# A change to a kernel

A Trainium2 kernel in raw Bass. Each change is traced through the code before it is run; then its result is given, and at the end why.

## The inputs

From the reference program:

~~~python
kernel_name = 'mk_lm_tower_d4_tok_ids256_r4_7a4506'
~~~

The reference program's inputs, by name, type and shape:

~~~text
x: int32 [64, 256]
itok_BS_0_255: int32 [64, 256]
itok_BS_0_511: int32 [64, 256]
itok_BS_0_127: int32 [64, 256]
itok_BS_0_63: int32 [64, 256]
itok_BS_0_3: int32 [64, 256]
L0_tok_E_et: float32 [64, 16]
L0_tok_E_fc: float32 [64, 16]
L0_tok_E_sc: float32 [128, 16]
L0_tok_E_of: float32 [128, 16]
L0_tok_E_tt: float32 [64, 16]
L0_tok_E_rc: float32 [4, 16]
L0_tok_W: float32 [64, 96]
L0_tok_b: float32 [64]
L0_tok_gamma: float32 [64]
L0_tok_beta: float32 [64]
L0_attn_Wq: float32 [64, 64]
L0_attn_Wk: float32 [64, 64]
L0_ffn_gamma: float32 [64]
L0_ffn_beta: float32 [64]
L0_ffn_Wr: float32 [64, 8]
L0_ffn_br: float32 [8]
L0_ffn_W1: float32 [8, 64, 128]
L0_ffn_b1: float32 [8, 128]
L0_ffn_W2: float32 [8, 128, 64]
L0_ffn_b2: float32 [8, 64]
L1_attn_w_qkv: float32 [64, 192]
L1_attn_b_qkv: float32 [192]
L1_attn_w_proj: float32 [64, 64]
L1_attn_b_proj: float32 [64]
L1_ffn_Wr: float32 [64, 8]
L1_ffn_br: float32 [8]
L1_ffn_W1: float32 [8, 64, 128]
L1_ffn_b1: float32 [8, 128]
L1_ffn_W2: float32 [8, 128, 64]
L1_ffn_b2: float32 [8, 64]
L1_ffn_gamma: float32 [64]
L1_ffn_beta: float32 [64]
L2_attn_WQ: float32 [64, 512]
L2_attn_WK: float32 [64, 512]
L2_attn_WV: float32 [64, 512]
L2_attn_Wout: float32 [512, 64]
L2_attn_bout: float32 [64]
L2_ffn_W_gat: float32 [64, 16]
L2_ffn_att_src: float32 [4, 4]
L2_ffn_att_dst: float32 [4, 4]
L2_ffn_b_gat: float32 [16]
L2_ffn_ln_gamma: float32 [16]
L2_ffn_ln_beta: float32 [16]
L2_ffn_W1: float32 [4, 64, 128]
L2_ffn_b1: float32 [4, 128]
L2_ffn_W2: float32 [4, 128, 64]
L2_ffn_b2: float32 [4, 64]
L2_ffn_edge_index: int32 [2, 262144]
L3_attn_w_qkv: float32 [64, 192]
L3_attn_w_proj: float32 [64, 64]
L3_attn_b_proj: float32 [64]
L3_attn_slopes: float32 [8]
L3_ffn_gate_w: float32 [64, 16]
L3_ffn_gate_b: float32 [16]
L3_ffn_w1: float32 [16, 64, 128]
L3_ffn_w2: float32 [16, 64, 128]
L3_ffn_w3: float32 [16, 128, 64]
~~~

## The kernel

This version passes the check below. Parts that the changes do not touch are left out, as marked.

~~~python
from contextlib import ExitStack
import concourse.bass as bass
from concourse import mybir
F32 = mybir.dt.float32
BF16 = mybir.dt.bfloat16
F16 = mybir.dt.float16
F32R = mybir.dt.float32r
I32 = mybir.dt.int32
ACT = mybir.ActivationFunctionType
ALU = mybir.AluOpType
AX = mybir.AxisListType
ds = bass.ds
P = 128
D = 64
B, S = 64, 256
TOKENS = B * S
TILES = TOKENS // P
TPB = S // P
BIG = 1e30
def bc(ap, axis, n):
    shape = list(ap.shape)
    shape.insert(axis, n)
    return ap.unsqueeze(axis).broadcast_to(shape)
def wait_apart(eng, sem, value, passed):
    eng.wait_ge(sem, value)
    eng.sem_inc(passed, 1)
def chain(eng, sem, i=0, per=0, base=0):
    n = [0]
    def link(ins):
        n[0] += 1
        ins.then_inc(sem, 1)
        eng.wait_ge(sem, base + i * per + n[0])
    link.count = n
# ... lines 34 to 41 left out
    def sb(self, name, shape, dt=F32):
        return self.ctx.enter_context(self.nc.sbuf_tensor(f"{self.name}_{name}", shape, dt))
# ... lines 44 to 72 left out
def embed(nc, g, ids, tables, W, b):
# ... lines 74 to 77 left out
    NG = len(groups)
# ... lines 79 to 84 left out
    with Stage(nc, "embed") as st:
# ... lines 86 to 100 left out
        hot = st.sb("hot", [P, 2, NG, 512], BF16)
# ... lines 102 to 105 left out
        cleared, loaded, own = st.sem("cleared"), st.sem("loaded"), st.sem("vec_own")
# ... lines 107 to 359 left out
def turned_norm(nc, g, name, src, keep=None, doubled=False, constant=False, known=False, again=None):
# ... lines 361 to 560 left out
def top2_steps(nc, v, link, st, L, G, E, hot, tmp):
# ... lines 562 to 565 left out
    diff_ready, exp_ready = st.sem("top2_diff"), st.sem("top2_exp")
# ... lines 567 to 593 left out
def route(nc, g, name, Wr, br, E, ahead):
    with Stage(nc, name) as st:
# ... lines 596 to 604 left out
        hot, tmp = g.X[:, :, 0:E], g.X[:, :, E:2 * E]
# ... lines 606 to 651 left out
    def __init__(self, nc, g, st, E, scratch, tiles=TILES):
# ... lines 653 to 684 left out
    def __init__(self, nc, st, W1, W2, b1=None, b2=None, Wg=None):
# ... lines 686 to 693 left out
        self.loaded, self.cleared, self.picked = st.sem("loaded"), st.sem("cleared"), st.sem("picked")
# ... lines 695 to 724 left out
class ExpertSort:
    def __init__(self, nc, g, st, W1, W2, W3):
# ... lines 727 to 736 left out
        self.weights = nc.dram_tensor("expert_rows", [E * P, 5 * D], F32).ap()
        self.built, self.blank, self.cleared, self.scattered, self.own = (
            st.sem(n) for n in ("rows_built", "blank", "rows_cleared", "scattered", "sort_own"))
        self.collected = st.sem("collected")
        self.fetched = [st.sem(f"fetched{k}") for k in range(SORTED_PARTS)]
# ... lines 742 to 745 left out
    def sync(self, sp):
        W1, W2, W3 = self.sources
        rows = self.weights.rearrange("(e p) f -> e p f", e=self.E)
# ... lines 749 to 773 left out
        vec, t = self.nc.vector, slice(8 * k, 8 * k + 8)
# ... lines 775 to 780 left out
def route_sorted(nc, g, name, Wr, br, sort, ahead):
    E, COUNT, DENSE = sort.E, sort.COUNT, TILES - SORTED
    with Stage(nc, name) as st:
# ... lines 784 to 789 left out
        banks = st.ps("logits", [P, 2, 3 * 512])[:]
# ... lines 791 to 793 left out
        both, below, all_ones = st.sb("both", [P, SORTED, E], BF16), st.sb("below", [P, P], BF16), st.sb("all_ones", [P, P], BF16)
# ... lines 795 to 800 left out
        hot, tmp = (room[:, 2 * n + k * TILES * E:2 * n + (k + 1) * TILES * E].rearrange("p (t e) -> p t e", e=E) for k in range(2))
        at = 2 * n + 2 * TILES * E
        keep = room[:, at:at + n].rearrange("p (e t) -> p e t", e=E)
        prod = room[:, 2 * n:4 * n].rearrange("p (c t e) -> p c t e", c=2, e=E)
# ... lines 805 to 809 left out
        loaded, own, part_full, shifted, exped, made = (
# ... lines 811 to 923 left out
def sorted_experts(nc, g, name, sort):
# ... lines 925 to 928 left out
    with Stage(nc, name) as st:
# ... lines 930 to 945 left out
        with nc.Block() as block:
# ... lines 947 to 970 left out
            def _(pe):
                def turn(j):
# ... lines 973 to 1238 left out
    def sb(name, shape, dt=F32):
        return ctx.enter_context(nc.sbuf_tensor(name, shape, dt))
# ... lines 1241 to 1243 left out
    g.XT = sb("XT", [P, TOKENS])
    g.GT = sb("GT", [P, TOKENS], BF16)
    g.hot_room = nc.alloc_sbuf_tensor_at("hot_room", [P, 5 * 1024], F32R, offset=nc.sbuf_base - 2 * TOKENS + 12 * 1024)
# ... lines 1247 to 1251 left out
def attn0(nc, g, I, pairs):
    scale = D ** -0.5
    halves = [slice(0, D), slice(D, P)]
    W = D + 1
    with Stage(nc, "attx") as kept:
# ... lines 1257 to 1259 left out
        with Stage(nc, "atta") as st:
# ... lines 1261 to 1277 left out
            with nc.Block() as block:
# ... lines 1279 to 1290 left out
                def _(pe):
# ... lines 1292 to 1313 left out
                    def turn(b):
# ... lines 1315 to 1394 left out
def attn2(nc, g, q, I):
    turned_norm(nc, g, "ln_ac", g.H, doubled=True)
    HEADS = 8
# ... lines 1398 to 1401 left out
    with Stage(nc, "attc") as st:
        room = g.X[0:D].rearrange("p t d -> p (t d)").rearrange("p (n c) -> p n c", c=HEADS * D)
        W = {w: room[:, n, :] for n, w in enumerate(("WQ", "WK", "WV"))}
# ... lines 1405 to 1435 left out
        with nc.Block() as block:
# ... lines 1437 to 1463 left out
            def _(pe):
# ... lines 1465 to 1493 left out
                def values(b):
# ... lines 1495 to 1687 left out
def attn1(nc, g, I):
    turned_norm(nc, g, "ln_attb", g.H, constant=True)
    HEADS, DH, NEIGHBOURS = 8, 8, 31
    SETS, GROUPS, ROWS = 2, 4, 32
# ... lines 1692 to 1696 left out
    lanes = [slice(ROWS * c, ROWS * c + ROWS) for c in range(GROUPS)]
    with Stage(nc, "attb") as st:
# ... lines 1699 to 1709 left out
        rows = st.sb("rows", [2 * HEADS, 2, P])
# ... lines 1711 to 1726 left out
        with nc.Block() as block:
            @block.sync
            def _(sp):
# ... lines 1730 to 1740 left out
                for b in range(B):
# ... lines 1742 to 1744 left out
                    for u in range(2):
                        for s in range(SETS):
                            at = (u * SETS + s) * GROUPS
                            sp.dma_start(q[DH:P:ROWS, b % NB, s, u, :], rows[at:at + GROUPS, b % 2, :]).then_inc(rows_in[b % 2], 16)
# ... lines 1749 to 1770 left out
            def _(pe):
# ... lines 1772 to 1783 left out
                def values(b):
# ... lines 1785 to 1852 left out
            def _(act):
# ... lines 1854 to 1865 left out
                def move_out(b):
# ... lines 1867 to 1869 left out
                    nc.scalar.copy(o[:, b % 2], o_p).then_inc(o_moved, 1)
# ... lines 1871 to 1878 left out
            def _(v):
                vec = nc.vector
                link = chain(v, own)
                vec.memset(wp[:], 0.0).then_inc(cleared, 1)
# ... lines 1883 to 1906 left out
                def move_rows(b):
                    if b >= 2:
                        v.wait_ge(rows_in[b % 2], 64 * (b // 2))
                    vec.tensor_copy(rows[:, b % 2, :], rows_p).then_inc(rows_ready, 1)
# ... lines 1911 to 1935 left out
def attn3(nc, g, I):
    turned_norm(nc, g, "ln_attd", g.H, known=True)
    HEADS, DH = 8, 8
    SETS, GROUPS, ROWS = 2, 4, 32
    NB = 4
    halves = [slice(0, D), slice(D, P)]
    lanes = [slice(ROWS * c, ROWS * c + ROWS) for c in range(GROUPS)]
    with Stage(nc, "attd") as st:
        w = st.sb("w", [P, 3 * D])
        both = st.sb("both", [P, 3 * D])
        wide = st.sb("wide", [P, 2, SETS, P])
        wp, bp = st.sb("wp", [P, D]), st.sb("bp", [P, D])
        nslope, mine = st.sb("nslope", [P, HEADS]), st.sb("mine", [P, SETS, GROUPS])
# ... lines 1949 to 1951 left out
        decay, qdec = st.sb("decay", [P, GROUPS, SETS, P]), st.sb("qdec", [P, SETS, P])
# ... lines 1953 to 1972 left out
        with nc.Block() as block:
            @block.sync
            def _(sp):
                for half in halves:
                    sp.dma_start(w[half, :], I["L3_attn_w_qkv"]).then_inc(loaded, 16)
                sp.dma_start(nslope[:], I["L3_attn_slopes"].partition_broadcast(P)).then_inc(loaded, 16)
                sp.dma_start(bp[:], I["L3_attn_b_proj"].partition_broadcast(P)).then_inc(loaded, 16)
                sp.wait_ge(cleared, 1)
# ... lines 1981 to 1985 left out
            def _(pool):
# ... lines 1987 to 1991 left out
                pool.wait_ge(exped, 1)
# ... lines 1993 to 2067 left out
            def _(act):
# ... lines 2069 to 2073 left out
                def move_out(b):
# ... lines 2075 to 2077 left out
                    nc.scalar.copy(oT[:, b % 2], o_p).then_inc(o_moved, 1)
# ... lines 2079 to 2082 left out
                m.then_inc(exped, 1)
                nc.scalar.activation(kdec[:], tmp8[:], ACT.Exp).then_inc(exped, 1)
                for s in range(SETS):
                    m = nc.scalar.activation(qdec[:, s, :], pos[:], ACT.Exp, scale=nslope_p[:, s:s + 1])
                m.then_inc(exped, 1)
# ... lines 2088 to 2093 left out
            def _(v):
                vec = nc.vector
                link = chain(v, own)
                vec.memset(wp[:], 0.0).then_inc(cleared, 1)
# ... lines 2098 to 2115 left out
                vec.reduce_sum(nslope_p[:], mine[:], AX.X).then_inc(tabs, 1)
                v.wait_ge(exped, 3)
                def decays(b):
# ... lines 2119 to 2123 left out
                    vec.tensor_tensor(prob[:, b % 2], r2[:].rearrange("p c (a n) -> p c a n", a=TPB),
                                      bc(decay[:].rearrange("p c s j -> p c (s j)"), 2, TPB), ALU.mult).then_inc(decayed, 1)
# ... lines 2126 to 2162 left out
class PairTable:
    def __init__(self, nc, st, W1, W2):
        self.E = E = W1.shape[0]
        self.W1, self.W2 = W1, W2
        self.table = nc.dram_tensor("expert_pairs", [E * E * P, PAIR], F32).ap()
        self.built = st.sem("pairs_built")
        self.BUILDS = 6 * E
    def sync(self, sp):
        E = self.E
        rows = self.table.rearrange("(a c p) (s f) -> a c p s f", a=E, c=E, s=2)
        for e in range(E):
            for half in range(2):
                d = slice(half * D, half * D + D)
                source = bc(self.W1[e], 1, E)
                sp.dma_start(rows[e, :, d, 0, 0:P].rearrange("c d f -> d c f"), source).then_inc(self.built, 16)
                sp.dma_start(rows[:, e, d, 1, 0:P].rearrange("a d f -> d a f"), source).then_inc(self.built, 16)
            source = bc(self.W2[e], 1, E)
            sp.dma_start(rows[e, :, :, 0, P:P + D].rearrange("c p f -> p c f"), source).then_inc(self.built, 16)
            sp.dma_start(rows[:, e, :, 1, P:P + D].rearrange("a p f -> p a f"), source).then_inc(self.built, 16)
def sequence_experts(nc, g, name, pairs, Wr, br, b1, b2, target, hide):
# ... lines 2183 to 2187 left out
    with Stage(nc, name) as st:
# ... lines 2189 to 2214 left out
        with nc.Block() as block:
            @block.sync
            def _(sp):
                for half in halves:
                    sp.dma_start(w[half, :], Wr).then_inc(loaded, 16)
                sp.dma_start(bias[:], br.partition_broadcast(B)).then_inc(loaded, 16)
# ... lines 2221 to 2287 left out
            def _(act):
                for turn in range(2):
                    act.wait_ge(shifted, turn + 1)
                    nc.scalar.activation(rw[:], rw[:], ACT.Exp).then_inc(exped, 1)
                act.wait_ge(gap_ready, 1)
                nc.scalar.activation(w2e[:], best2[:], ACT.Exp).then_inc(gap_exped, 1)
# ... lines 2294 to 2312 left out
            def _(v):
                vec = nc.vector
                link = chain(v, own)
                def softmax(turn):
                    link(vec.tensor_reduce(mx[:], rw[:], AX.XY, ALU.max))
                    vec.tensor_scalar(rw[:], rw[:], mx[:], None, ALU.subtract).then_inc(shifted, 1)
                    v.wait_ge(exped, turn)
# ... lines 2320 to 2390 left out
class EdgeOrder:
# ... lines 2392 to 2395 left out
        self.plus, self.minus, self.turn = st.sb("plus", [P, 8]), st.sb("minus", [P, 8]), st.sb("turn", [P, 6])
        self.lane_i, self.bits = st.sb("lane_i", [P, 1], I32), st.sb("bits", [P, 1], I32)
# ... lines 2398 to 2426 left out
        self.at = {"vector": 0, "sync": 0}
# ... lines 2428 to 2437 left out
    def load(self, sp, edges):
        rows = edges.rearrange("two (p f) -> two p f", p=P)
        sp.dma_start(self.bufs[0].bitcast(I32), rows[0]).then_inc(self.loaded, 16)
        sp.dma_start(self.other.bitcast(I32), rows[1]).then_inc(self.loaded, 16)
    def signs(self, v):
        vec = self.nc.vector
        link = chain(v, self.signs_own)
# ... lines 2445 to 2452 left out
    def vector(self, v):
        vec, n = self.nc.vector, self.at["vector"]
        self.at["vector"] += 1
        kind, k, b, part, parity, *swaps = self.slots[n]
        src, to, other = self.bufs[parity], self.bufs[1 - parity], self.other
# ... lines 2458 to 2483 left out
        else:
            d = k - self.row_bits
            first = b == d - 1
            mine = self.plus[:, d:d + 1] if first else self.turn[:, b:b + 1]
# ... lines 2488 to 2494 left out
    def sync(self, sp):
# ... lines 2496 to 2507 left out
        for mine, theirs in self.partners(bit):
            sp.dma_start(self.other[mine, cols], self.bufs[result][theirs, cols]).then_inc(self.swapped[part], 16)
# ... lines 2510 to 2513 left out
    def search(self, pool, beat):
        gp, g = self.nc.gpsimd, self.g
        C = 16
# ... lines 2517 to 2520 left out
        places = [flat[:, 9 * 512 + n * C * wide:9 * 512 + (n + 1) * C * wide] for n in range(2)]
# ... lines 2522 to 2525 left out
        def look(table, width, turn, counts):
# ... lines 2527 to 2534 left out
            for n in range(chunks):
# ... lines 2536 to 2538 left out
                pool.wait_ge(self.gathered[n % 2], 16 * C * (turn * chunks // 2 + n // 2 + 1))
# ... lines 2540 to 2560 left out
HEADS2, CH = 4, 16
TAB = CH + HEADS2
ST = 2 * HEADS2 + CH
class Gat:
    def __init__(self, nc, g, ctx):
        def sb(name, shape, dt=F32):
            return ctx.enter_context(nc.sbuf_tensor("gat_" + name, shape, dt))
        flat = g.X[:].rearrange("p t d -> p (t d)")
        self.keys, self.dst, self.src_row, self.keep = (flat[:, n * ROW:(n + 1) * ROW] for n in range(4))
# ... lines 2570 to 2583 left out
    def tables(self, nc, ctx):
        self.table = ctx.enter_context(nc.sbuf_tensor("gat_table", [P, TILES, TAB], F32))
# ... lines 2586 to 2590 left out
def lane_of_nodes(nc, g, q, order):
    with Stage(nc, "ends") as st:
# ... lines 2593 to 2595 left out
        count, hot, tri = st.sb("count", [P, P]), st.sb("hot", [P, 2, P]), st.sb("tri", [P, P])
# ... lines 2597 to 2602 left out
        with nc.Block() as block:
# ... lines 2604 to 2619 left out
            def _(pe):
                pe.wait_ge(hot_ready, 2)
                nc.tensor.matmul(count_p[:], hot[:, 0, :], hot[:, 1, :], start=True, stop=True).then_inc(counted, 1)
# ... lines 2623 to 2627 left out
            def _(v):
# ... lines 2629 to 2637 left out
                for n in range(2):
                    vec.tensor_scalar(hot[:, n, :], iota[:], parts[:, n:n + 1], None, ALU.is_equal).then_inc(hot_ready, 1)
# ... lines 2640 to 2652 left out
def locate_runs(nc, g, q, order):
    with Stage(nc, "runs") as st:
# ... lines 2655 to 2661 left out
        with nc.Block() as block:
# ... lines 2663 to 2674 left out
            def _(v):
# ... lines 2676 to 2699 left out
                link(vec.tensor_tensor(a[:], a[:], node[:], ALU.add))
                link(vec.tensor_copy(q.start_row[:], a[:]))
                table_row(vec, link, q.first_row[:], ends[:, 0:1], first_tmp[:])
                link(vec.tensor_tensor(q.keep[:, 1:], dst[:, 1:], dst[:, :-1], ALU.is_equal))
# ... lines 2704 to 2718 stand in the diff
    def __init__(self, nc, g, q, st):
        self.nc, self.g = nc, g
        room = g.XT[:, TOKENS // 2:TOKENS // 2 + 3 * 1024].rearrange("p (k n) -> p k n", k=3)
        self.src = q.src_row.bitcast(I32).rearrange("p (n c) -> p n c", c=CHUNK)[:, :, BY_DMA:]
        self.whole, self.place = room[:, 0, 0:HOT_COLUMNS], room[:, 1, 0:HOT_COLUMNS]
        self.blocks = [(at, min(P, HOT_COLUMNS - at)) for at in range(0, HOT_COLUMNS, P)]
        self.turned = room[:, 2].bitcast(F16)[:, 0:len(self.blocks) * P]
        self.pt = st.ps("places", [P, 2 * 512])
# ... lines 2727 to 2730 left out
    def vector(self, v):
        vec = self.nc.vector
        whole = self.whole.bitcast(I32)
        vec.tensor_scalar(whole.rearrange("p (n c) -> p n c", c=ON_PE), self.src, LOW_BITS, None,
# ... lines 2735 to 2739 left out
        for n, (at, width) in enumerate(self.blocks):
# ... lines 2741 to 2745 left out
        for a, b, rows in ((0, 512, P), (512, full * P, P), (full * P, (full + 1) * P, width)):
# ... lines 2747 to 2750 left out
        full, (at, width) = len(self.blocks) - 1, self.blocks[-1]
# ... lines 2752 to 2755 left out
def node_logits(nc, g, q, W, att_src, att_dst):
    with Stage(nc, "nodes") as st:
        w = st.sb("w", [P, CH])
        att = st.sb("att", [P, 2, CH])
        prod = st.sb("prod", [P, TILES, CH])
# ... lines 2761 to 2764 left out
        own, loaded, cleared, full, tabled, out, zeroed = (
            st.sem(n) for n in ("vec_own", "loaded", "cleared", "full", "tabled", "out", "zeroed"))
        ends_out, end_gathered, lane_end_made = (st.sem(n) for n in ("ends_out", "end_gathered", "lane_end_made"))
        places = HotPlaces(nc, g, q, st)
        with nc.Block() as block:
            @block.sync
            def _(sp):
                sp.dma_start(q.t_end.rearrange("(p t) c -> p (t c)", p=P), q.end_row[:]).then_inc(ends_out, 16)
                sp.dma_start(w[0:D, :], W).then_inc(loaded, 16)
                sp.dma_start(w[D:P, :], W).then_inc(loaded, 16)
                for n, t in enumerate((att_src, att_dst)):
                    sp.dma_start(att[:, n, :], t.rearrange("h e -> (h e)").partition_broadcast(P)).then_inc(loaded, 16)
                sp.wait_ge(cleared, 3)
# ... lines 2778 to 2787 left out
                sp.wait_ge(places.places_out, places.OUT)
# ... lines 2789 to 2801 left out
            def _(v):
                vec = nc.vector
                link = chain(v, own)
                vec.memset(zeros[:], 0.0).then_inc(cleared, 1)
                vec.memset(neutral[:, HEADS2:], 0.0).then_inc(cleared, 1)
                vec.memset(neutral[:, 0:HEADS2], -BIG).then_inc(cleared, 1)
# ... lines 2808 to 2812 left out
                for n, logits in enumerate((q.table[:, :, CH:TAB], q.a_dst[:])):
                    link(vec.tensor_tensor(prod[:], h, bc(att[:, n, :], 1, TILES), ALU.mult))
                    vec.reduce_sum(logits, prod[:].rearrange("p t (h e) -> p t h e", h=HEADS2), AX.X).then_inc(tabled, 1)
# ... lines 2816 to 2827 left out
class RunningSoftmax:
    def __init__(self, st, parts, C, decay=None, reset=None):
        self.C = C
        self.diff = st.sb("diff", [parts, 2, C, HEADS2])
        self.reset = st.sb("reset", [parts, C]) if reset is None else reset
        self.decay = st.sb("decay", [parts, C, HEADS2]) if decay is None else decay
        self.addend = st.sb("addend", [parts, C, HEADS2 + CH])
    def maxima(self, v, link, out, before, e, keep):
        C = self.C
# ... lines 2837 to 2840 left out
        v.tensor_tensor(self.diff[:, 0], e, out[:, :, 0:HEADS2], ALU.subtract)
        v.tensor_tensor(self.diff[:, 1, 0, :], before[:, 0:HEADS2], out[:, 0, 0:HEADS2], ALU.subtract)
        link(v.tensor_tensor(self.diff[:, 1, 1:], out[:, 0:C - 1, 0:HEADS2], out[:, 1:C, 0:HEADS2], ALU.subtract))
        return v.tensor_scalar(self.diff[:, 1], self.diff[:, 1], 0.0, None, ALU.min)
    def sums(self, v, link, out, before, keep, values, weights=None):
        C = self.C
        v.tensor_tensor(self.decay[:], self.diff[:, 1], bc(keep, 2, HEADS2), ALU.mult)
        w = self.diff[:, 0]
        if weights is None:
            v.tensor_copy(self.addend[:, :, 0:HEADS2], w)
        else:
            v.tensor_tensor(self.addend[:, :, 0:HEADS2], w, weights, ALU.mult)
        for h in range(HEADS2):
            m = v.tensor_tensor(self.addend[:, :, HEADS2 + 4 * h:HEADS2 + 4 * h + 4], values[:, :, 4 * h:4 * h + 4],
                                bc(w[:, :, h], 2, 4), ALU.mult)
        link(m)
        for c in range(HEADS2 + CH):
            h = c if c < HEADS2 else (c - HEADS2) // 4
            m = v.tensor_tensor_scan(out[:, :, HEADS2 + c], self.decay[:, :, h], self.addend[:, :, c],
                                     before[:, HEADS2 + c:HEADS2 + c + 1], ALU.mult, ALU.add)
        return m
def leaky(v, out, x):
    return v.scalar_tensor_tensor(out, x, 0.2, x, ALU.mult, ALU.max)
# ... lines 2864 to 2878 stand in the diff
        pow2 = st.sb("pow2", [P, LOW_BITS], I32)
        tabs_p, weights_p, dst_p = (st.ps(n, [P, 512]) for n in ("tabs_p", "weights_p", "dst_p"))
        reset = tabs_p[:, 0:HEADS2 * W].rearrange("p (h t) -> p h t", h=HEADS2)
        keep, att_p = tabs_p[:, HEADS2 * W:HEADS2 * W + C], tabs_p[:, HEADS2 * W + C:HEADS2 * W + C + CH]
        at = HEADS2 * W + C + CH
        bits = tabs_p[:, at:at + LOW_BITS * ON_PE].bitcast(I32).rearrange("p (s t) -> p s t", s=LOW_BITS)
# ... lines 2885 to 2901 stand in the diff
        banks = [st.ps(f"bank{m}", [P, WIDE]) for m in range(BANKS)]
        (split, numbered, powers, att_in, hot_ready, bank_full, fetched_in, halved, selected, pe_passed, act_passed, dve_passed, bits_ready) = (
            st.sem(n) for n in ("split", "numbered", "powers", "att_in", "hot_ready", "bank_full", "fetched_in", "halved", "selected",
                                "pe_passed", "act_passed", "dve_passed", "bits_ready"))
        starts_spaced = st.sem("starts_spaced")
        spaced, scattered, first_in, firsts_out = (st.sem(n) for n in ("spaced", "scattered", "first_in", "firsts_out"))
        cleared, own, idx_ready, rows_used, passed, diff_ready, exped, sums_ready, state_ready, starts_used = (
            st.sem(n) for n in ("cleared", "vec_own", "idx_ready", "rows_used", "pool_passed", "diff_ready", "exped",
# ... lines 2910 to 2915 stand in the diff
                src = q.t_starts[0:EDGES, :].rearrange("(p f) c -> p f c", p=P)
                dst = q.t_state[0:EDGES, :].rearrange("(p f) c -> p f c", p=P)
                sp.dma_start(att[:], att_src.rearrange("h e -> (h e)").partition_broadcast(P)).then_inc(att_in, 16)
                sp.sem_inc(stored[0], 16)
                sp.sem_inc(stored[1], 16)
# ... lines 2921 to 2929 stand in the diff
                    for k in range(2):
                        c = 2 * i + k
                        if more:
                            sp.wait_ge(starts_used, c + 1)
                            first_dst(c + 2, k)
                        if k in numbers and (more or k == 0):
                            for j in range(LANE_SLOTS, GROUPS):
                                columns(c + 1, j)
                        if k in numbers and more:
                            for j in range(LANE_SLOTS):
                                columns(c + 2, j)
                        sp.wait_ge(state_ready, c + 2)
                        sp.dma_start(dst[:, ds(c * C, C), :], state[:, k]).then_inc(stored[k], 16)
                for j in range(LANE_SLOTS):
                    columns(0, j)
                for n in range(2):
                    for j in range(LANE_SLOTS, GROUPS):
                        columns(n, j)
                    for j in range(LANE_SLOTS):
# ... lines 2949 to 2959 left out
                for k in range(2):
                    sp.wait_ge(stored[k], 16 * (NI + 1))
            @block.gpsimd
            def _(pool):
# ... lines 2964 to 2970 stand in the diff
                    for c in range(BY_DMA):
                        if c and banks_before is not None:
                            wait_apart(pool, bank_full, banks_before + c * ON_PE // BY_DMA, passed)
# ... lines 2974 to 2981 stand in the diff
                        out=q.t_starts, out_offset=bass.IndirectOffsetOnAxis(ap=q.start_row[:, t:t + 1], axis=0),
                        in_=q.a_dst[:, t, :], in_offset=None).then_inc(scattered, 16)
                    if t < SPACED_STARTS:
                        if t:
                            pool.wait_ge(starts_spaced, t)
                        nc.gpsimd.memset(spacer[:, 1], 0.0).then_inc(starts_spaced, 1)
# ... lines 2988 to 2991 left out
                with pool.Fori(1, NI) as i:
                    for k in range(2):
                        gather(2 * i + k, k, (2 * i + k) * ON_PE - PACE_BEHIND)
            @block.tensor
# ... lines 2996 to 3006 stand in the diff
                pe.wait_ge(split, 3)
                with pe.Fori(0, NI) as i:
                    for k in range(2):
                        for j in range(GROUPS):
                            fetch(2 * i + k, j, k)
            @block.scalar
# ... lines 3013 to 3030 stand in the diff
                    act.wait_ge(stored[k], 16 * i + 16)
# ... lines 3032 to 3040 stand in the diff
                    turn_sums(c, k)
                    turn_totals(k)
                def during(c, k, i):
                    take(c + 1, 0, 1 - k)
                    take(c + 1, 1, 1 - k)
                    take(c + 1, 2, 1 - k)
                    exps(c)
                    turn_maxima(k, i)
# ... lines 3049 to 3055 stand in the diff
                for n in range(2):
                    for j in range(GROUPS):
                        take(n, j, n)
                alone(0, 0, 0)
# ... lines 3060 to 3066 left out
            def _(v):
# ... lines 3068 to 3070 left out
                def fetch(c, k):
                    return vec.tensor_copy(idx[:, k], src_row[:, ds(c * C, C)])
                def low_bits(c):
                    at = src_row[:, ds(c * C + BY_DMA, ON_PE)]
                    v.wait_ge(selected, c * GROUPS + 2)
                    vec.tensor_tensor(bits, bc(at, 1, LOW_BITS), bc(pow2[:], 2, ON_PE), ALU.bitwise_and).then_inc(bits_ready, 1)
# ... lines 3077 to 3086 stand in the diff
                        prepare(n, j + 2, k)
# ... lines 3088 to 3098 stand in the diff
                        v.wait_ge(halved, s + 1)
                    vec.tensor_copy(to, at[:, :, 0, :]).then_inc(halved, 1)
                    v.wait_ge(halved, LOW_BITS)
                    vec.copy_predicated(to, taken(LOW_BITS - 1, 1), at[:, :, 1, :]).then_inc(selected, 1)
                    v.sem_clear(halved)
                def logits(c, k, i):
                    link = chain(v, own, c, PER, 0)
                    now = q.keep[:, ds(c * C, C)]
                    vec.tensor_scalar(reset[:, :, 1:], bc(now, 1, HEADS2), -1.0, BIG, ALU.add, ALU.mult)
                    link(vec.tensor_copy(keep, now))
                    v.wait_ge(starts_in[k], 16 * i + 16)
                    for h in range(HEADS2):
                        m = vec.tensor_tensor_scan(a_dst[:, k, h, :], keep, starts[:, k, :, h], a_dst[:, 1 - k, h, C - 1:C],
                                                   ALU.mult, ALU.add)
                    m.then_inc(starts_used, 1)
                    v.wait_ge(starts_used, c + 1)
                    v.wait_ge(selected, (c + 1) * GROUPS + 2)
                    values = rows[:, k, BY_DMA:, 0:CH]
                    link(vec.tensor_tensor(prod, values.rearrange("p t (h e) -> p t h e", h=HEADS2),
                                           bc(att_p.rearrange("p (h e) -> p h e", h=HEADS2), 1, ON_PE), ALU.mult))
                    link(vec.reduce_sum(rows[:, k, BY_DMA:, CH:TAB], prod, AX.X))
                    assert link.count[0] == FIRST
                def maxima(c, k, i, more):
                    link = chain(v, own, c, PER, FIRST)
                    v.wait_ge(gathered[k], 16 * BY_DMA * i + 16 * BY_DMA)
                    if more:
                        fetch(c + 2, k).then_inc(idx_ready, 1)
                    v.wait_ge(state_ready, c + 1)
                    vec.tensor_copy(inp_m[:, :, 0], acc_m[:, :, C])
                    e = inp_m[:, :, 1:]
                    link(vec.tensor_tensor(e, rows[:, k, :, CH:TAB].rearrange("p t h -> p h t"), a_dst[:, k], ALU.add))
                    link(leaky(vec, e, e))
                    link(vec.tensor_tensor_scan(acc_m.rearrange("p h t -> p (h t)"), reset.rearrange("p h t -> p (h t)"),
                                                inp_m.rearrange("p h t -> p (h t)"), 0.0, ALU.add, ALU.max))
                    vec.tensor_tensor(diff[:, 0], e, acc_m[:, :, 1:], ALU.subtract)
                    link(vec.tensor_tensor(diff[:, 1], acc_m[:, :, 0:C], acc_m[:, :, 1:], ALU.subtract))
                    vec.scalar_tensor_tensor(diff[:, 1], diff[:, 1], 0.0, reset[:, :, 1:], ALU.min, ALU.add).then_inc(diff_ready, 1)
                    assert link.count[0] == PER - FIRST
# ... lines 3137 to 3153 stand in the diff
                    fetch(k, k).then_inc(idx_ready, 1)
                v.wait_ge(powers, LOW_BITS)
                low_bits(0)
                values = q.table[:, :, 0:CH].rearrange("p (b u) c -> p b u c", b=BLOCKS)
                for b in range(BLOCKS):
                    m = vec.tensor_scalar(whole[:, b].bitcast(I32), values[:, b].bitcast(I32), 12, 12, ALU.logical_shift_right,
# ... lines 3160 to 3162 left out
                for b in range(BLOCKS):
                    m = vec.tensor_copy(parts[:, 0, b], whole[:, b])
                m.then_inc(split, 1)
                for b in range(BLOCKS):
                    m = vec.tensor_tensor(parts[:, 1, b], values[:, b], whole[:, b], ALU.subtract)
                m.then_inc(split, 1)
                v.wait_ge(numbered, 1)
                vec.tensor_copy(nodes[:], nodes_i[:]).then_inc(numbered, 1)
                v.wait_ge(numbered, 2)
                v.wait_ge(cleared, 5)
                v.wait_ge(split, 3)
                v.wait_ge(att_in, 16)
                vec.tensor_copy(att_p, att[:]).then_inc(cleared, 1)
                v.wait_ge(cleared, 6)
# ... lines 3177 to 3208 left out
def carry_states(nc, g, q):
    with Stage(nc, "carry") as st:
# ... lines 3211 to 3215 left out
        mine, prior = st.sb("mine", [P, 1], I32), st.sb("prior", [P, 1], I32)
# ... lines 3217 to 3221 left out
        loaded, moved, own, diff_ready, exped, done, first_in, weighed, merged_ready, stored = (
            st.sem(n) for n in ("loaded", "moved", "vec_own", "diff_ready", "exped", "done", "first_in",
                                "weighed", "merged_ready", "stored"))
        firsts_in, cleared, carried = (st.sem(n) for n in ("firsts_in", "cleared", "carried"))
        with nc.Block() as block:
            @block.sync
            def _(sp):
# ... lines 3229 to 3231 left out
                sp.dma_start(mine[:], q.t_edge_dst[0, :].unsqueeze(1)).then_inc(firsts_in, 16)
                sp.wait_ge(cleared, 1)
# ... lines 3234 to 3247 left out
            def _(act):
                act.wait_ge(diff_ready, 1)
                nc.scalar.activation(soft.diff[:], soft.diff[:], ACT.Exp).then_inc(exped, 1)
                act.wait_ge(diff_ready, 2)
                nc.scalar.activation(weight[:], weight[:], ACT.Exp).then_inc(weighed, 1)
            @block.vector
            def _(v):
# ... lines 3255 to 3259 left out
                vec.memset(prior[:], -1).then_inc(cleared, 1)
# ... lines 3261 to 3265 left out
                soft.maxima(vec, link, out, states[:, 0, :], tails[:, :, 0:HEADS2], cont[:]).then_inc(diff_ready, 1)
                v.wait_ge(exped, 1)
                soft.sums(vec, link, out, states[:, 0, :], cont[:], tails[:, :, 2 * HEADS2:],
                          weights=tails[:, :, HEADS2:2 * HEADS2]).then_inc(done, 1)
# ... lines 3270 to 3278 left out
                vec.tensor_tensor(weight[:, 1, :], first[:, 0:HEADS2], merged[:, 0:HEADS2], ALU.subtract).then_inc(diff_ready, 1)
# ... lines 3280 to 3288 left out
def node_gates(nc, g, q, b_gat, gamma, beta, ahead):
    E = 4
    GROUPS = 4
    GT = TILES // GROUPS
    with Stage(nc, "gates") as st:
        flat = g.X[:].rearrange("p t d -> p (t d)")
        run = flat[:, 0:TILES * ST].rearrange("p (t c) -> p t c", c=ST)
        diff = st.sb("diff", [P, GROUPS, 2, GT, HEADS2])
# ... lines 3297 to 3302 left out
        hot, tmp = (g.XT[:, at:at + TILES * E].rearrange("p (t e) -> p t e", e=E) for at in (TOKENS // 2, TOKENS // 2 + TILES * E))
        own, loaded, diff_ready, exped, var_ready, std_ready = (
            st.sem(n) for n in ("vec_own", "loaded", "diff_ready", "exped", "var_ready", "std_ready"))
        gathered = [st.sem(f"gathered{n}") for n in range(GROUPS)]
        gates = GateSplit(nc, g, st, E, tmp[:])
        with nc.Block() as block:
            parts = {}
            @block.sync
            def _(sp):
                for n, t in enumerate((b_gat, gamma, beta)):
                    sp.dma_start(params[:, n, :], t.partition_broadcast(P)).then_inc(loaded, 16)
                ahead.sync(sp)
            @block.vector
            def _(v):
# ... lines 3317 to 3321 left out
                for n in range(GROUPS):
# ... lines 3323 to 3326 left out
                    vec.tensor_tensor(diff[:, n, 1], own_e[:, s], m[:, s], ALU.subtract).then_inc(diff_ready, 1)
                    v.wait_ge(exped, n + 1)
# ... lines 3329 to 3357 left out
            def _(act):
                for n in range(GROUPS):
                    act.wait_ge(diff_ready, n + 1)
                    nc.scalar.activation(diff[:, n], diff[:, n], ACT.Exp).then_inc(exped, 1)
                act.wait_ge(var_ready, 1)
                nc.scalar.activation(mean[:], mean[:], ACT.Sqrt, bias=g.eps[:], scale=1.0 / CH).then_inc(std_ready, 1)
# ... lines 3364 to 3447 left out
~~~

## The check

Each version is built for the chip and then run in the instruction-level simulator with its race detector on. The run must end, and the outputs must be finite and agree with the reference within bounds. A version can fail by a data race, a semaphore race, a deadlock, NaN or inf, wrong values, a read of memory that it has not written, or a refusal by the build. The simulator fills memory that was never written with NaN and refuses most reads of bytes that still belong to an earlier tile.

## Change 1, to the kernel above

~~~diff
--- before.py
+++ after.py
@@ -2704,15 +2704,17 @@
                 link(vec.memset(q.keep[:, 0:1], 0.0))
                 table_row(vec, link, q.src_row.bitcast(I32), keys, dst)
 CHUNK = 64
-GROUPS, PER_GROUP = 6, 5
-ON_PE = GROUPS * PER_GROUP
+GROUP_SIZES = (5, 4, 5, 4, 5, 4)
+GROUPS, WIDEST = len(GROUP_SIZES), max(GROUP_SIZES)
+GROUP_AT = [sum(GROUP_SIZES[:j]) for j in range(GROUPS)]
+ON_PE = sum(GROUP_SIZES)
 BY_DMA = CHUNK - ON_PE
 CHUNKS = ROW // CHUNK
 BLOCKS = 4
 LOW_PLACES = TILES // BLOCKS
 LOW_BITS = LOW_PLACES.bit_length() - 1
 HOT_COLUMNS = CHUNKS * ON_PE
-PACE_BEHIND = 2 * PER_GROUP
+PACE_BEHIND = 2 * WIDEST
 SPACER = 256
 SPACED_STARTS = 64
 class HotPlaces:
@@ -2864,15 +2866,16 @@
 def edge_softmax(nc, g, q, att_src):
     C, W = CHUNK, CHUNK + 1
     NI = CHUNKS // 2
-    PARTS, BANKS, LANE_SLOTS = 2, 5, GROUPS // 2
+    PARTS, BANKS, LANE_SLOTS = 2, WIDEST, GROUPS // 2
     LOW = LOW_PLACES
     WIDE = LOW * CH
     PERH = CH // HEADS2
     with Stage(nc, "edges") as st:
         starts = st.sb("starts", [P, 2, C, HEADS2])
         idx = st.sb("idx", [P, 2, C], I32)
-        inp_s, acc_s, decay = (st.sb(n, [P, HEADS2, 1 + PERH, W]) for n in ("inp_s", "acc_s", "decay"))
-        lanes = st.sb("lanes", [P, LANE_SLOTS, PER_GROUP, P], F16)
+        inp_s, acc_s = (st.sb(n, [P, 1 + PERH, HEADS2, W]) for n in ("inp_s", "acc_s"))
+        decay = st.sb("decay", [P, HEADS2, W])
+        lanes = st.sb("lanes", [P, LANE_SLOTS, WIDEST, P], F16)
         att, spacer = st.sb("att", [P, CH]), st.sb("spacer", [P, 2, SPACER], BF16)
         first = st.sb("first", [P, HEADS2])
         nodes_i, nodes = st.sb("nodes_i", [P, BLOCKS], I32), st.sb("nodes", [P, BLOCKS])
@@ -2885,17 +2888,17 @@
         weights = weights_p[:, 0:HEADS2 * C].rearrange("p (h t) -> p h t", h=HEADS2)
         a_dst = dst_p[:].rearrange("p (k h t) -> p k h t", k=2, h=HEADS2)
         state = g.GT[:].bitcast(F32)[:, 0:2 * C * ST].rearrange("p (k c r) -> p k c r", k=2, r=ST)
-        hot = g.hot_room[:].rearrange("p (s b t e) -> p s b t e", s=2, b=BLOCKS, t=PER_GROUP)
+        hot = g.hot_room[:].rearrange("p (s b t e) -> p s b t e", s=2, b=BLOCKS, t=WIDEST)
         parts = g.part_room[:].rearrange("p (s b u c) -> p s b u c", s=PARTS, b=BLOCKS, c=CH)
-        fetched = g.XT[:, TOKENS // 2:TOKENS // 2 + 2 * PER_GROUP * WIDE].rearrange(
-            "p (s t u c) -> p s t u c", s=2, t=PER_GROUP, c=CH)
+        fetched = g.XT[:, TOKENS // 2:TOKENS // 2 + 2 * WIDEST * WIDE].rearrange(
+            "p (s t u c) -> p s t u c", s=2, t=WIDEST, c=CH)
         whole = g.XT[:, TOKENS // 2:TOKENS // 2 + TILES * CH].rearrange("p (b u c) -> p b u c", b=BLOCKS, c=CH)
-        at = TOKENS // 2 + 2 * PER_GROUP * WIDE
+        at = TOKENS // 2 + 2 * WIDEST * WIDE
         rows = g.XT[:, at:at + 2 * C * TAB].rearrange("p (k c r) -> p k c r", k=2, r=TAB)
         at += 2 * C * TAB
         diff = g.XT[:, at:at + 2 * HEADS2 * C].rearrange("p (k h t) -> p k h t", k=2, h=HEADS2)
         at += 2 * HEADS2 * C
-        prod = st.sb("prod", [P, ON_PE, HEADS2, PERH])[:]
+        prod = inp_s[:].rearrange("p j h t -> p (j h t)")[:, 0:ON_PE * CH].rearrange("p (t h e) -> p t h e", h=HEADS2, e=PERH)
         flat_stats = g.stats[:].rearrange("p t s -> p (t s)")
         inp_m, acc_m = (flat_stats[:, n * HEADS2 * W:(n + 1) * HEADS2 * W].rearrange("p (h t) -> p h t", h=HEADS2) for n in range(2))
         places = q.t_place.rearrange("c e -> (c e)")
@@ -2910,6 +2913,10 @@
                                 "sums_ready", "state_ready", "starts_used"))
         gathered, starts_in, stored = ([st.sem(f"{n}{k}") for k in range(2)] for n in ("gathered", "starts_in", "stored"))
         lanes_in = [st.sem(f"lanes_in{j}") for j in range(GROUPS)]
+        def last_in_bank(j, t):
+            before = [(GROUP_AT[m] + t - turn * ON_PE) for turn in (0, 1) for m in range(GROUPS)
+                      if t < GROUP_SIZES[m] and (turn or m < j)]
+            return max(before)
         with nc.Block() as block:
             @block.sync
             def _(sp):
@@ -2921,9 +2928,9 @@
                 def columns(n, j):
                     if not (isinstance(n, int) and n == 0 and j < LANE_SLOTS):
                         sp.wait_ge(hot_ready, n * GROUPS + j + 1 - LANE_SLOTS)
-                    at = (n * ON_PE + j * PER_GROUP) * P
-                    sp.dma_start(lanes[:, j % LANE_SLOTS].rearrange("p t e -> p (t e)"),
-                                 places[ds(at, PER_GROUP * P)].partition_broadcast(P)).then_inc(lanes_in[j], 16)
+                    at = (n * ON_PE + GROUP_AT[j]) * P
+                    sp.dma_start(lanes[:, j % LANE_SLOTS, 0:GROUP_SIZES[j]].rearrange("p t e -> p (t e)"),
+                                 places[ds(at, GROUP_SIZES[j] * P)].partition_broadcast(P)).then_inc(lanes_in[j], 16)
                 def first_dst(n, k):
                     sp.dma_start(starts[:, k], src[:, ds(n * C, C), :]).then_inc(starts_in[k], 16)
                 def two(i, more, numbers=range(2)):
@@ -2964,7 +2971,6 @@
                 nc.gpsimd.iota(nodes_i[:], pattern=[[1, BLOCKS]], base=0, channel_multiplier=BLOCKS).then_inc(numbered, 1)
                 for s in range(LOW_BITS):
                     nc.gpsimd.memset(pow2[:, s:s + 1], LOW >> (s + 1)).then_inc(powers, 1)
-                pool.sem_inc(spaced, 1)
                 def gather(n, k, banks_before):
                     pool.wait_ge(idx_ready, n + 1)
                     wait_apart(pool, rows_used, n + 1, passed)
@@ -2974,8 +2980,6 @@
                         nc.gpsimd.indirect_dma_start(
                             out=rows[:, k, c, :], out_offset=None, in_=q.t_table,
                             in_offset=bass.IndirectOffsetOnAxis(ap=idx[:, k, c:c + 1], axis=0)).then_inc(gathered[k], 16)
-                        wait_apart(pool, spaced, n * BY_DMA + c + 1, passed)
-                        nc.gpsimd.memset(spacer[:, 0], 0.0).then_inc(spaced, 1)
                 gather(0, 0, None)
                 for t in range(TILES):
                     nc.gpsimd.indirect_dma_start(
@@ -2996,11 +3000,11 @@
             def _(pe):
                 def fetch(n, j, k):
                     wait_apart(pe, hot_ready, n * GROUPS + j + 1, pe_passed)
-                    for t in range(PER_GROUP):
-                        pe.wait_ge(fetched_in, n * ON_PE + j * PER_GROUP + t + 1)
+                    for t in range(GROUP_SIZES[j]):
+                        pe.wait_ge(fetched_in, n * ON_PE + last_in_bank(j, t) + 1 + BANKS)
                         for b in range(BLOCKS):
                             for p in range(PARTS):
-                                m = nc.tensor.matmul(banks[t % BANKS][:], hot[:, (k * GROUPS + j) % 2, b, t, :],
+                                m = nc.tensor.matmul(banks[t][:], hot[:, (k * GROUPS + j) % 2, b, t, :],
                                                      parts[:, p, b].rearrange("p u c -> p (u c)"),
                                                      start=b == 0 and p == 0, stop=b == BLOCKS - 1 and p == PARTS - 1)
                         m.then_inc(bank_full, 1)
@@ -3013,18 +3017,20 @@
             def _(act):
                 act.sem_inc(fetched_in, BANKS)
                 act.sem_inc(state_ready, 1)
-                def take(n, j, k, some=range(PER_GROUP)):
+                def take(n, j, k, some=range(WIDEST)):
                     if some[0] == 0:
                         wait_apart(act, selected, n * GROUPS + j + 1, act_passed)
                     for t in some:
-                        act.wait_ge(bank_full, n * ON_PE + j * PER_GROUP + t + 1)
+                        if t >= GROUP_SIZES[j]:
+                            continue
+                        act.wait_ge(bank_full, n * ON_PE + GROUP_AT[j] + t + 1)
                         nc.scalar.copy(fetched[:, (k * GROUPS + j) % 2, t].rearrange("p u c -> p (u c)"),
-                                       banks[t % BANKS][:]).then_inc(fetched_in, 1)
+                                       banks[t][:]).then_inc(fetched_in, 1)
                 def exps(c):
                     act.wait_ge(diff_ready, c + 1)
                     nc.scalar.activation(weights, diff[:, 0], ACT.Exp)
-                    nc.scalar.activation(inp_s[:, :, 0, 1:], diff[:, 0], ACT.Exp).then_inc(exped, 1)
-                    nc.scalar.activation(decay[:, :, :, 1:], bc(diff[:, 1], 2, 1 + PERH), ACT.Exp).then_inc(exped, 1)
+                    nc.scalar.activation(inp_s[:, 0, :, 1:], diff[:, 0], ACT.Exp).then_inc(exped, 1)
+                    nc.scalar.activation(decay[:, :, 1:], diff[:, 1], ACT.Exp).then_inc(exped, 1)
                 def by_time(k):
                     return state[:, k].rearrange("p c r -> p r c")
                 def turn_maxima(k, i):
@@ -3032,9 +3038,9 @@
                     nc.scalar.copy(by_time(k)[:, 0:HEADS2, :], acc_m[:, :, 1:])
                 def turn_sums(c, k):
                     act.wait_ge(sums_ready, c + 1)
-                    nc.scalar.copy(by_time(k)[:, 2 * HEADS2:, :].rearrange("p (h e) c -> p h e c", h=HEADS2), acc_s[:, :, 1:, 1:])
+                    nc.scalar.copy(by_time(k)[:, 2 * HEADS2:, :].rearrange("p (h e) c -> p e h c", h=HEADS2), acc_s[:, 1:, :, 1:])
                 def turn_totals(k):
-                    nc.scalar.copy(by_time(k)[:, HEADS2:2 * HEADS2, :], acc_s[:, :, 0, 1:]).then_inc(state_ready, 1)
+                    nc.scalar.copy(by_time(k)[:, HEADS2:2 * HEADS2, :], acc_s[:, 0, :, 1:]).then_inc(state_ready, 1)
                 def alone(c, k, i):
                     exps(c)
                     turn_maxima(k, i)
@@ -3049,7 +3055,7 @@
                     take(c + 1, 3, 1 - k)
                     take(c + 1, 4, 1 - k, range(2))
                     turn_sums(c, k)
-                    take(c + 1, 4, 1 - k, range(2, PER_GROUP))
+                    take(c + 1, 4, 1 - k, range(2, WIDEST))
                     turn_totals(k)
                     for j in range(5, GROUPS):
                         take(c + 1, j, 1 - k)
@@ -3077,10 +3083,10 @@
                     v.wait_ge(bits_ready, c + 1)
                 def prepare(n, j, k):
                     if not (isinstance(n, int) and n == 0 and j < 2):
-                        v.wait_ge(bank_full, n * ON_PE + (j - 1) * PER_GROUP)
+                        v.wait_ge(bank_full, n * ON_PE + (GROUP_AT[j - 1] if j else -GROUP_SIZES[-1]))
                     v.wait_ge(lanes_in[j], 16 * n + 16)
                     for b in range(BLOCKS):
-                        m = vec.tensor_scalar(hot[:, (k * GROUPS + j) % 2, b], lanes[:, j % LANE_SLOTS], nodes[:, b:b + 1], None, ALU.is_equal)
+                        m = vec.tensor_scalar(hot[:, (k * GROUPS + j) % 2, b, 0:GROUP_SIZES[j]], lanes[:, j % LANE_SLOTS, 0:GROUP_SIZES[j]], nodes[:, b:b + 1], None, ALU.is_equal)
                     m.then_inc(hot_ready, 1)
                 def ahead(n, j, k):
                     if j + 2 < GROUPS:
@@ -3088,11 +3094,12 @@
                     elif not (isinstance(n, int) and n == CHUNKS - 1):
                         prepare(n + 1, j + 2 - GROUPS, 1 - k)
                 def select(n, j, k):
-                    at = fetched[:, (k * GROUPS + j) % 2]
-                    to = rows[:, k, BY_DMA + j * PER_GROUP:BY_DMA + (j + 1) * PER_GROUP, 0:CH]
-                    taken = lambda s, w: bc(bits[:, s, j * PER_GROUP:(j + 1) * PER_GROUP], 2, w * CH)
+                    mine = slice(GROUP_AT[j], GROUP_AT[j] + GROUP_SIZES[j])
+                    at = fetched[:, (k * GROUPS + j) % 2, 0:GROUP_SIZES[j]]
+                    to = rows[:, k, BY_DMA + mine.start:BY_DMA + mine.stop, 0:CH]
+                    taken = lambda s, w: bc(bits[:, s, mine], 2, w * CH)
                     half = lambda a, b: at[:, :, a:b, :].rearrange("p t u c -> p t (u c)")
-                    wait_apart(v, fetched_in, n * ON_PE + (j + 1) * PER_GROUP + BANKS, dve_passed)
+                    wait_apart(v, fetched_in, n * ON_PE + mine.stop + BANKS, dve_passed)
                     for s in range(LOW_BITS - 1):
                         w = LOW >> (s + 1)
                         vec.copy_predicated(half(0, w), taken(s, w), half(w, 2 * w)).then_inc(halved, 1)
@@ -3137,17 +3144,19 @@
                 def sums(c, k):
                     vec.tensor_copy(inp_s[:, :, :, 0], acc_s[:, :, :, C])
                     v.wait_ge(exped, 2 * c + 2)
-                    values = rows[:, k, :, 0:CH].rearrange("p t (h e) -> p h e t", h=HEADS2)
-                    vec.tensor_tensor(inp_s[:, :, 1:, 1:], values, bc(weights, 2, PERH), ALU.mult).then_inc(rows_used, 1)
+                    values = rows[:, k, :, 0:CH].rearrange("p t (h e) -> p e h t", h=HEADS2)
+                    vec.tensor_tensor(inp_s[:, 1:, :, 1:], values, bc(weights, 1, PERH), ALU.mult).then_inc(rows_used, 1)
                     v.wait_ge(rows_used, c + 3)
-                    vec.tensor_tensor_scan(acc_s[:].rearrange("p h j t -> p (h j t)"), decay[:].rearrange("p h j t -> p (h j t)"),
-                                           inp_s[:].rearrange("p h j t -> p (h j t)"), 0.0, ALU.mult, ALU.add).then_inc(sums_ready, 1)
+                    for e in range(1 + PERH):
+                        m = vec.tensor_tensor_scan(acc_s[:, e].rearrange("p h t -> p (h t)"), decay[:].rearrange("p h t -> p (h t)"),
+                                                   inp_s[:, e].rearrange("p h t -> p (h t)"), 0.0, ALU.mult, ALU.add)
+                    m.then_inc(sums_ready, 1)
                     v.wait_ge(sums_ready, c + 1)
                 vec.memset(a_dst[:, 1, :, C - 1:C], 0.0).then_inc(cleared, 1)
                 vec.memset(acc_m[:, :, C:W], -BIG).then_inc(cleared, 1)
                 vec.memset(acc_s[:, :, :, C:W], 0.0).then_inc(cleared, 1)
                 vec.memset(reset[:, :, 0:1], -BIG).then_inc(cleared, 1)
-                vec.memset(decay[:, :, :, 0:1], 0.0).then_inc(cleared, 1)
+                vec.memset(decay[:, :, 0:1], 0.0).then_inc(cleared, 1)
                 v.sem_inc(rows_used, 2)
                 v.sem_inc(selected, 2)
                 for k in range(2):
~~~

### Trace

1. Hunks in order.
 - Constants: six groups of 5 become sizes (5,4,5,4,5,4). `GROUP_AT`=[0,5,9,14,18,23], `ON_PE` 30→27, `BY_DMA` 34→37, `WIDEST`=5, `PACE_BEHIND` stays 10.
 - `edge_softmax` tiles: `inp_s`, `acc_s` become [P,5,4,65], `decay` [P,4,65], and `lanes` is sized by `WIDEST`.
 - Views: `hot` and `fetched` keep their size; `prod` moves from its own tile into the first 432 columns of `inp_s`.
 - `last_in_bank(j,t)` is new.
 - SP `columns`: slices of 4 or 5, offset `GROUP_AT[j]`.
 - Pool: the `spaced` waits, increment and spacer memsets go.
 - PE `fetch`: bank `t`, new wait on `fetched_in`.
 - ACT `take`, `exps`, `turn_sums`, `turn_totals`: new indices.
 - DVE `prepare`, `select`, `sums`, memsets: new indices; one scan becomes five.

2. Sizes outside the diff. `TILES`=128, so `LOW_PLACES`=32 and `LOW_BITS`=5. `bits` starts at 260+64+16=340 and needs 135 columns, ending at 475 of 512. The ranges `(512, full * P, P)` in `HotPlaces` need more than four blocks, which fits `ROW`=2048: 32 chunks, `HOT_COLUMNS`=864, six full blocks and one of 96. The ranges become 0–512, 512–768 and 768–896 with 96 rows, inside the 1024 columns of `pt`. The size of `t_place` and `OUT` are left out. `HotPlaces.src` cuts `BY_DMA:`, 27 columns, matching `c=ON_PE`.

3. PE bank reuse. Does each write of `banks[t]` wait for the last copy out of that bank? `fetched_in` starts at 5, and taking item x makes it x+6. For j=1,t=0 the previous use is item 0: the wait is 27n+6, exactly its take. For j=2,t=4 bank 4 was skipped by group 1; the maximum is 0+4, wait 27n+10, item 4 taken. For j=0,t=3 it is group 5 of the previous chunk, 23+3-27=-1, wait 27n+5, item 27n-1 taken. For j=0,t=4 it is group 4: 22-27=-5, wait 27n+1. At n=0 the waits are 2,3,4,5,1, all met by the initial 5. ACT takes in item order and the ScalarE queue is strict FIFO, so the count identifies the items. No PSUM collision follows.

4. ACT `take`. `bank_full` threshold 27n+`GROUP_AT[j]`+t+1 is the count after that matmul group. Odd groups skip t=4, so 27 increments a chunk. The split `take(c+1, 4, ...)` is group 4, size 5: two, then three. DVE `select` waits `n * ON_PE + mine.stop + BANKS`; for j=5 that is 27n+32, all 27 taken plus 5. Its slices 37+0..37+27 cover rows 37–63. Counts agree.

5. `prepare` reuses hot slot j%2, last read by group j-2. For j≥2 `GROUP_AT[j-1]` is the end of j-2. For j=1, 27n+0 is the end of the previous group 5. For j=0, 27n-4 is the end of group 4. All exact. Column t=4 of odd groups is neither written nor read, and lanes and hot are sliced alike.

6. `columns`: slots j%3 keep their `hot_ready` guard; `lanes_in[j]` still receives 16 a chunk. Group 5 reads places 27n+23..27n+26, the last at n=31 ending at 864. In bounds if `t_place` follows `HOT_COLUMNS`; its declaration is not printed.

7. Pool removal. The removed waits were `spaced`, incremented only by Pool's own memsets to `spacer[:, 0]`, which nothing printed reads. Which orders remain for `rows` and `idx`? `idx_ready`, `rows_used` and `gathered` remain. `maxima` waits 592i+592=16·37·(i+1), and the fetch of the next index into the same slot follows it, so two gathers never overlap on one `gathered[k]`. Unspaced indirect DMAs already occur for t≥64 in the start scatter; gathers in one run touch different rows. No data order is lost.

8. Pacing deadlock? For chunk n at c=36 the wait is 27n-10+26=27n+16, an item in group 3 of chunk n. ACT takes chunk n in `during(n-1)`, and the waits there lead to `gathered` of n-1, issued earlier on Pool, whose own last threshold is 27(n-1)+16. For chunk 1 (its call is left out) ACT takes both first chunks before `alone(0, 0, 0)`. No cycle.

9. `prod` inside `inp_s`: does it overwrite live scan input? It covers columns 0–431: all of plane 0 and part of plane 1. It is written in `logits(c)`, read by the linked `reduce_sum`, then dead. ACT writes `inp_s[:, 0, :, 1:]` in `exps(c)` only after `diff_ready` c+1, which `maxima(c)` raises after those links. That closes prod against ACT.

10. The other direction: could `logits(c+1)` run between `exps(c)` and the scans of `sums(c)`? `logits(c+1)` waits `selected` ≥ (c+2)*6+2, all six groups of c+1. In `during(c)` ACT takes group 5 only after `turn_sums(c, k)`, which waits `sums_ready` c+1. So in steady state the scans must precede that `logits`. Chunk 1 is the exception, since its takes precede `alone(0, 0, 0)`; the DVE main loop that orders `logits(1)` against `sums(0)` is left out. `sums` ends with `v.wait_ge(sums_ready, c + 1)`, so any `logits` written after it finds the scans complete.

11. New layout of the recurrence. `inp_s` column 0 of every plane comes from `acc_s[..., C]`; plane 0 from ACT; planes 1–4 from the multiply. Hence all 1300 elements are written before the scans. `values` is p e h t, `bc(weights, 1, PERH)` is [P,4,4,64] indexed by h: the same products. Each scan covers 260 elements with decay 0 at each head's column 0, restarting from the carried value. `wait_ge(rows_used, c + 3)` makes copy and multiply visible first. The five scans are independent of each other: disjoint `acc_s[:, e]`, common inputs read only. The last one's increment covers the earlier ones, since VectorE is strict FIFO.

12. Operands. The multiply reads `weights` from PSUM and `values` from SBUF: one PSUM input, which the Trainium skill permits. Every operand has three free dimensions, as the old output and broadcast had. The scans have two SBUF inputs starting at partition 0, so no quadrant mismatch.

13. `turn_sums` writes p e h c from `acc_s[:, 1:, :, 1:]`: [P,4,4,64] both, features 4h+e preserved. `turn_totals` uses plane 0. Overwriting `acc_s` in `sums(c+1)` follows the `state_ready` c+2 wait in `maxima(c+1)`. ACT's next `decay` write follows `diff_ready` c+2, after the scans. The decay memset covers all four heads; `cleared` counts are unchanged. Space shrinks.

14. Weighing. Bank waits, group indices, layouts and handshakes all close. The riskiest new access is `prod` over `inp_s`; it is closed by `turn_sums` waiting `sums_ready` ahead of the group 5 takes and by `wait_ge(sums_ready, c + 1)`. What stays open is left-out text: the DVE order for chunk 1 and the `t_place` size. The forecast is that the version passes.

Verdict before the run: it passes the check (chance of passing: 84 in 100).

### Result

The version passed the check. It also gave the right result on a Trainium2 chip.

## Why change 1 passed

A near version failed with a data race:

~~~text
PsumBankConflict: PSUM bank conflict (core 0): Activation WRITE(edges_tabs_p) and the earlier DVE READ(edges_tabs_p) both use PSUM bank 0, partitions 0-31, and nothing orders them: the earlier instruction is DVE instruction #4629 and engine Activation is only synchronized with DVE instructions through #4624.
Prior Instruction I-35437 : DVE CopyPredicated out=[dt.float32@XT_set+8192:[[16384, 128], [512, 5], [1, 256]]] in=[dt.int32@edges_tabs_p_set+350:[[512, 128], [1, 5], [0, 256]], dt.float32@XT_set+8448:[[16384, 128], [512, 5], [1, 256]]]  update:S[edges_halved]++1
[cut]
~~~

From that version to this one (the hunks that bear on the fault; 4 others are left out):

~~~diff
--- before.py
+++ after.py
@@ -2875,4 +2875,5 @@
         idx = st.sb("idx", [P, 2, C], I32)
         inp_s, acc_s = (st.sb(n, [P, 1 + PERH, HEADS2, W]) for n in ("inp_s", "acc_s"))
+        decay = st.sb("decay", [P, HEADS2, W])
         lanes = st.sb("lanes", [P, LANE_SLOTS, WIDEST, P], F16)
         att, spacer = st.sb("att", [P, CH]), st.sb("spacer", [P, 2, SPACER], BF16)
@@ -2881,11 +2882,9 @@
         pow2 = st.sb("pow2", [P, LOW_BITS], I32)
         tabs_p, weights_p, dst_p = (st.ps(n, [P, 512]) for n in ("tabs_p", "weights_p", "dst_p"))
-        decay = tabs_p[:, 0:HEADS2 * W].rearrange("p (h t) -> p h t", h=HEADS2)
-        at = HEADS2 * W
-        reset, att_p = tabs_p[:, at:at + W], tabs_p[:, at + W:at + W + CH]
-        at += W + CH
+        reset = tabs_p[:, 0:HEADS2 * W].rearrange("p (h t) -> p h t", h=HEADS2)
+        keep, att_p = tabs_p[:, HEADS2 * W:HEADS2 * W + C], tabs_p[:, HEADS2 * W + C:HEADS2 * W + C + CH]
+        at = HEADS2 * W + C + CH
         bits = tabs_p[:, at:at + LOW_BITS * ON_PE].bitcast(I32).rearrange("p (s t) -> p s t", s=LOW_BITS)
         weights = weights_p[:, 0:HEADS2 * C].rearrange("p (h t) -> p h t", h=HEADS2)
-        keep = weights_p[:, HEADS2 * C:HEADS2 * C + C]
         a_dst = dst_p[:].rearrange("p (k h t) -> p k h t", k=2, h=HEADS2)
         state = g.GT[:].bitcast(F32)[:, 0:2 * C * ST].rearrange("p (k c r) -> p k c r", k=2, r=ST)
~~~

The place that could most easily break is the bank behind `tabs_p`. It holds `bits`, which the DVE reads in every `copy_predicated` of `select`, as well as `reset`, `keep` and `att_p`. In this version only DVE lines touch it: ACT's `decay` write goes to its own SBUF tile, `decay = st.sb("decay", [P, HEADS2, W])`.

The near version put `decay` into `tabs_p`. Its `exps` write to `decay` on ScalarE then met the `CopyPredicated` whose mask is `edges_tabs_p_set+350`. That offset is `at` in the near layout: 260+65+16=341, plus 9, the start of group 2's columns. ACT waits `diff_ready` before that write, which orders it after `maxima` but not after a later `select`; the message says it is synchronised through DVE #4624 while the read is #4629. The columns differ, but the bank and quadrant are the same.

The rule is in the message and in the Trainium skill's PSUM page: two engines need an order per bank and quadrant, whatever the address. ACT's remaining PSUM write in `exps`, `weights`, lies in `weights_p`, away from `bits`; in this version `keep` has also left that bank.

The trace in hindsight. The forecast was right. Steps 3 and 4 close the bank reuse and steps 9 to 11 the `prod` overlay; the waits recount correctly. The trace never asked which engines share the bank of `tabs_p`; step 2 only added up its columns, and step 13 ordered the `decay` write by address alone.

Step 8's "an item in group 3 of chunk n" stands: the count 27n+16 is reached at offset 15 of the chunk, and group 3 covers offsets 14 to 17. Step 7's "incremented only by Pool's own memsets" overlooks `pool.sem_inc(spaced, 1)`, which is Pool's own as well and is also removed, so its conclusion holds. 

Steps 2, 6, 8 and 10 leaned on left-out lines: `t_place`, `OUT`, the first calls and the DVE loop. The pass settles those doubts for this run.

To carry over. When a tile written by one engine moves between SBUF and a shared PSUM tile, list every engine that touches that bank and check an order between each pair, even where the columns are disjoint.
